# A change to a kernel

A Trainium2 kernel in Tile for eight cores. Each change is traced through the code before it is run; then its result is given, and at the end why.

## The inputs

From the reference program:

~~~python
kernel_name = 'mk_adaln_d1_jaxref_r4_c97d4c'
~~~

The reference program's inputs, by name, type and shape, before any split over the cores:

~~~text
L0_attn_x: bfloat16 [2, 2048, 256]
L0_attn_rms_mix_w: bfloat16 [256]
L0_attn_rms_ffn_w: bfloat16 [256]
L0_attn_Wg: bfloat16 [256, 256]
L0_attn_bg: bfloat16 [256]
L0_attn_Wv: bfloat16 [256, 256]
L0_attn_bv: bfloat16 [256]
L0_attn_Wd: bfloat16 [256, 256]
L0_attn_bd: bfloat16 [256]
L0_attn_W_gate: bfloat16 [768, 256]
L0_attn_W_up: bfloat16 [768, 256]
L0_attn_W_out: bfloat16 [256, 768]
L0_ffn_router_w: bfloat16 [256, 8]
L0_ffn_w1: bfloat16 [8, 256, 704]
L0_ffn_v1: bfloat16 [8, 256, 704]
L0_ffn_w2: bfloat16 [8, 704, 256]
L0_ffn_bias: bfloat16 [256]
L0_c: bfloat16 [2, 256]
L0_wmod: bfloat16 [256, 1536]
~~~

## The kernel

This version passes the check below.

~~~python
import numpy as np
from concourse import bass, mybir
from concourse.libnrt import ArmIdentity, get_dma_mask_from_physical
F32 = mybir.dt.float32
BF = mybir.dt.bfloat16
A = mybir.AluOpType
AF = mybir.ActivationFunctionType
ET = mybir.EngineType
X = mybir.AxisListType.X
G8 = [list(range(8))]
C = 160
R = C - 128
E0 = 3
def input_shard_spec():
    return {"L0_attn_x": ("core_a", ("core_b", "hbm"), None), "L0_c": ("core_a", None)}
def kernel(tc, ins, outs):
    nc = tc.nc
    pid = nc.gpsimd.partition_id()
    onehot = np.zeros((8, 8), np.float32)
    for r in range(8):
        if r % 4:
            onehot[r, r - 1] = 1.0
    onehot_d = nc.inline_tensor(onehot, name="carry_onehot")
    with tc.sbuf_pool(name="sb", bufs=1) as sb, tc.psum_pool(name="ps", bufs=1) as ps, \
            tc.tile_pool(name="dram", bufs=1, space=bass.MemoryType.DRAM) as dram, \
            tc.manual_schedule(engines={ET.PE, ET.Activation, ET.DVE, ET.SP}):
        body(tc, nc, ins, outs, pid, onehot_d, sb, ps, dram)
def body(tc, nc, ins, outs, pid, onehot_d, sb, ps, dram):
    V, S, P, T, Y = nc.vector, nc.scalar, nc.gpsimd, nc.tensor, nc.sync
    x_d = ins["L0_attn_x"]
    LNEXP = "natural_log_exp_and_others"
    def bank(tag, bufs, dt):
        return ps.tile([128, 512 if dt == F32 else 1024], dt, name=tag, tag=tag, bufs=bufs)
    def pH(dt=F32):
        return bank("pH", 4, dt)
    def pA(dt=F32):
        return bank("pA", 2, dt)
    def pY(dt=F32):
        return bank("pY", 2, dt)
    def fl(ap):
        return ap.rearrange("p a b -> p (a b)")
    cols = sb.tile([128, 1, 2], BF, name="cols")
    S.dma_start(out=cols[:, 0, :], in_=ins["L0_c"][0].rearrange("(k p) -> p k", p=128), allow_slow_non_contiguous=True)
    S.preload_act_table_set(LNEXP)
    x = sb.tile([128, 4, 256], BF, name="x")
    Y.dma_start(out=x[:], in_=x_d[0].rearrange("(j p) d -> p j d", p=128))
    wmod = sb.tile([128, 2, 1536], BF, name="wmod", tag="wm")
    wmd = ins["L0_wmod"].rearrange("(k p) n -> p k n", p=128)
    Y.dma_start(out=wmod[:, :, 0:512], in_=wmd[:, :, 0:512])
    wnat = {}
    for n in ("Wd", "Wg", "Wv"):
        wnat[n] = sb.tile([128, 2, 256], BF, name="n_" + n)
        Y.dma_start(out=wnat[n][:], in_=ins["L0_attn_" + n].rearrange("(c p) d -> p c d", p=128))
    names = [None, "L0_attn_rms_mix_w", "L0_attn_rms_ffn_w", "L0_attn_bg", "L0_attn_bv", "L0_attn_bd"]
    prow = sb.tile([10, 128], BF, name="prow")
    for i in range(1, 6):
        Y.dma_start(out=prow[i * 2 - 2:i * 2], in_=ins[names[i]].rearrange("(k p) -> k p", p=128))
    Y.dma_start(out=wmod[:, :, 512:1536], in_=wmd[:, :, 512:1536])
    identb = sb.tile([128, 128], BF, name="identb")
    identf = sb.tile([128, 128], F32, name="identf")
    onesb = sb.tile([128, 128], BF, name="onesb")
    trib = sb.tile([128, 128], BF, name="trib")
    iotar = sb.tile([128, C], BF, name="iotar")
    slot = sb.tile([128, 2], F32, name="slot")
    zer = sb.tile([128, 512], F32, name="zer")
    eps5 = sb.tile([128, 1], F32, name="eps5")
    eps6 = sb.tile([128, 1], F32, name="eps6")
    V.memset(eps5[:], 1e-5)
    V.memset(eps6[:], 1e-6)
    V.memset(onesb[:], 1.0)
    V.memset(identb[:], 1.0)
    V.memset(identf[:], 1.0)
    V.memset(trib[:], 1.0)
    V.memset(zer[:], 0.0)
    junk = sb.tile([128, 512], BF, name="junk")
    V.memset(junk[:], 0.0)
    P.affine_select(identf[:], identf[:], [[-1, 128]], A.is_equal, 0.0, base=0, channel_multiplier=1)
    P.affine_select(identb[:], identb[:], [[-1, 128]], A.is_equal, 0.0, base=0, channel_multiplier=1)
    ohm = sb.tile([128, 8], F32, name="ohm")
    P.dma_start(out=ohm[:], in_=onehot_d[bass.ds(pid, 1), :].to_broadcast([128, 8]))
    biasb = sb.tile([128, 256], BF, name="biasb")
    P.dma_start(out=biasb[:], in_=ins["L0_ffn_bias"][:].unsqueeze(0).to_broadcast([128, 256]))
    P.affine_select(trib[:], trib[:], [[1, 128]], A.is_gt, 0.0, base=0, channel_multiplier=-1)
    P.iota(iotar[:], [[1, C]], base=1, channel_multiplier=0, allow_small_or_imprecise_dtypes=True)
    P.iota(slot[:, 0:1], [[0, 1]], base=1, channel_multiplier=1, allow_small_or_imprecise_dtypes=True)
    for q in range(4):
        P.iota(slot[q * R:(q + 1) * R, 1:2], [[0, 1]], base=129, channel_multiplier=1, allow_small_or_imprecise_dtypes=True)
    for n in ("W_gate", "W_up"):
        wnat[n] = sb.tile([128, 6, 256], BF, name="n_" + n)
        Y.dma_start(out=wnat[n][:], in_=ins["L0_attn_" + n].rearrange("(c p) d -> p c d", p=128))
    wnat["W_out"] = sb.tile([128, 2, 768], BF, name="n_W_out")
    Y.dma_start(out=wnat["W_out"][:], in_=ins["L0_attn_W_out"].rearrange("(c p) d -> p c d", p=128))
    rwb = sb.tile([128, 2, 8], BF, name="rwb")
    Y.dma_start(out=rwb[:], in_=ins["L0_ffn_router_w"].rearrange("(k p) e -> p k e", p=128))
    w1 = sb.tile([128, 8, 2, 640], BF, name="w1")
    v1 = sb.tile([128, 8, 2, 640], BF, name="v1")
    wvt = sb.tile([128, 8, 2, 128], BF, name="wvt")
    w2 = sb.tile([128, 8, 5, 256], BF, name="w2")
    w2t = sb.tile([128, 8, 256], BF, name="w2t")
    def load_expert(e):
        for wt, n in ((w1, "w1"), (v1, "v1")):
            Y.dma_start(out=wt[:, e], in_=ins["L0_ffn_" + n][e, :, 0:640].rearrange("(k p) f -> p k f", p=128))
        if e % 4 == 0:
            for k in range(2):
                for o, n in ((0, "w1"), (64, "v1")):
                    Y.dma_start(out=wvt[:, e:e + 4, k, o:o + 64], in_=ins["L0_ffn_" + n][e:e + 4, k * 128:(k + 1) * 128, 640:704].rearrange("e p f -> p e f"))
            Y.dma_start(out=w2t[64:128, e:e + 4], in_=ins["L0_ffn_w2"][e:e + 4, 640:704].rearrange("e p d -> p e d"))
        Y.dma_start(out=w2[:, e], in_=ins["L0_ffn_w2"][e, 0:640].rearrange("(k p) d -> p k d", p=128))
    for e in range(E0):
        load_expert(e)
    def warm(n):
        pj = pH()
        for _ in range(n):
            T.matmul(pj[:], lhsT=onesb[:], rhs=junk[:], start=True, stop=True)
    sg0 = sb.tile([128, 2], F32, name="sg0")
    sc = sb.tile([128, 2], BF, name="sc")
    V.tensor_scalar(sg0[:], cols[:, 0, :], -1.0, 80.0, A.mult, A.min)
    S.activation(sg0[:], sg0[:], AF.Exp)
    st1 = sb.tile([128, 4, 6], F32, name="st1")
    mv1 = sb.tile([128, 4, 2], F32, name="mv1")
    rs1 = sb.tile([128, 4], F32, name="rs1")
    nm1 = sb.tile([128, 1], F32, name="nm1")
    z = sb.tile([128, 4, 256], F32, name="z", tag="s0")
    def stats(st, mv, j, src):
        V.bn_stats(st[:, j, :], src)
        V.bn_aggr(mv[:, j, :], st[:, j, :])
    def rstd(rs, mv, a, b):
        S.activation(rs[:, a:b], mv[:, a:b, 1], AF.Ln, bias=eps5[:])
        S.activation(rs[:, a:b], rs[:, a:b], AF.Exp, scale=-0.5)
    def zv(j):
        V.tensor_scalar(z[:, j, :], x[:, j, :], mv1[:, j, 0:1], rs1[:, j:j + 1], A.subtract, A.mult)
    for j in (0, 1):
        V.bn_stats(st1[:, j, :], x[:, j, :])
    for j in (0, 1):
        V.bn_aggr(mv1[:, j, :], st1[:, j, :])
    rstd(rs1, mv1, 0, 2)
    for j in (2, 3):
        V.bn_stats(st1[:, j, :], x[:, j, :])
    V.scalar_tensor_tensor(nm1[:], mv1[:, 0, 0:1], -1.0, rs1[:, 0:1], A.mult, A.mult)
    S.activation(z[:, 0, :], x[:, 0, :], AF.Identity, bias=nm1[:], scale=rs1[:, 0:1])
    for j in (2, 3):
        V.bn_aggr(mv1[:, j, :], st1[:, j, :])
    rstd(rs1, mv1, 2, 4)
    V.tensor_scalar(sg0[:], sg0[:], 1.0, None, A.add)
    V.reciprocal(sg0[:], sg0[:])
    zv(1)
    V.tensor_tensor(sc[:], sg0[:], cols[:, 0, :], A.mult)
    scb = sb.tile([128, 2, 128], BF, name="scb")
    P.tensor_copy(scb[:], sc[:].unsqueeze(2).to_broadcast([128, 2, 128]))
    pm = pY()
    def modcols(a, b):
        for j in range(a, b):
            for k in range(2):
                T.matmul(pm[:, j:j + 1], lhsT=wmod[:, k, j * 128:(j + 1) * 128], rhs=sc[:, k:k + 1], start=(k == 0), stop=(k == 1))
    warm(9)
    modcols(0, 4)
    warm(4)
    zv(2)
    zv(3)
    mod1 = sb.tile([128, 4], F32, name="mod1")
    ca1 = sb.tile([128, 2], F32, name="ca1")
    V.tensor_copy(mod1[:], pm[:, 0:4])
    V.tensor_scalar(ca1[:], mod1[:, 2:4], 1.0, None, A.add)
    sa = mod1[:, 0:2]
    h1T = sb.tile([128, 2, 512], F32, name="h1T", tag="s2")
    sq1 = sb.tile([128, 2, 512], BF, name="sq1", tag="sq")
    ptz = [pA(), pA()]
    for j in range(4):
        for k in range(2):
            T.transpose(ptz[k][:, j * 128:(j + 1) * 128], z[:, j, k * 128:(k + 1) * 128], identf[:])
    for k in range(2):
        S.activation(sq1[:, k, :], ptz[k][:], AF.Square, bias=sa[:, k:k + 1], scale=ca1[:, k:k + 1])
        q = 1 - k
        V.tensor_scalar(h1T[:, q, :], ptz[q][:], ca1[:, q:q + 1], sa[:, q:q + 1], A.mult, A.add)
    wT, ptw = {}, {}
    for n in ("Wd", "Wg", "Wv"):
        wT[n] = sb.tile([128, 2, 256], BF, name="t_" + n)
        ptw[n] = pH(BF)
        for k in range(2):
            for c in range(2):
                T.transpose(ptw[n][:, k * 256 + c * 128:k * 256 + (c + 1) * 128], wnat[n][:, c, k * 128:(k + 1) * 128], identb[:])
    pr1 = pH()
    def ssq(pr, sq):
        for k in range(2):
            T.matmul(pr[:], lhsT=onesb[:], rhs=sq[:, k, :], start=(k == 0), stop=(k == 1))
    rr = sb.tile([128, 512], F32, name="rr")
    def rms(pr):
        S.activation(rr[:], pr[:], AF.Ln, bias=eps6[:], scale=1.0 / 256)
        S.activation(rr[:], rr[:], AF.Exp, scale=-0.5)
    warm(2)
    T.matmul(pr1[:], lhsT=onesb[:], rhs=sq1[:, 0, :], start=True, stop=False)
    T.matmul(pr1[:], lhsT=onesb[:], rhs=sq1[:, 1, :], start=False, stop=True)
    rms(pr1)
    S.preload_act_table_set("sigmoid_and_others")
    colf = sb.tile([128, 6, 2], F32, name="colf")
    ptc = pH(BF)
    T.transpose(ptc[:, 0:10], prow[:], identb[0:10, 0:10])
    for n in ("Wd", "Wg", "Wv"):
        V.tensor_copy(fl(wT[n][:]), ptw[n][:, 0:512])
    V.tensor_copy(fl(colf[:, 1:6, :]), ptc[:, 0:10])
    modcols(4, 12)
    pgb = pY()
    for o in (512, 1280):
        for k in range(2):
            T.matmul(pgb[:, (o > 512) * 256:(o > 512) * 256 + 256], lhsT=scb[:, k, :], rhs=wmod[:, k, o:o + 256], start=(k == 0), stop=(k == 1))
    xn = sb.tile([128, 2, 512], BF, name="xn")
    for k in range(2):
        V.scalar_tensor_tensor(xn[:, k, :], h1T[:, k, :], colf[:, 1, k:k + 1], rr[:], A.mult, A.mult)
    mod2 = sb.tile([128, 8], F32, name="mod2")
    gsrc = sb.tile([128, 512], F32, name="gsrc")
    gt1 = sb.tile([128, 512], F32, name="gt1")
    gab = sb.tile([128, 512], F32, name="gab")
    gcol = sb.tile([128, 3, 2], F32, name="gcol")
    cb1 = sb.tile([128, 2], F32, name="cb1")
    rwx = sb.tile([128, 2, 3, 8], F32, name="rwx")
    rwh = sb.tile([128, 2, 3, 2, 8], BF, name="rwh")
    V.tensor_copy(mod2[:], pm[:, 4:12])
    sbm, ga = mod2[:, 2:4], gcol[:, 2, :]
    def clampg(t, u, src, eng):
        eng.tensor_scalar(t, src, 0.0, -0.5, A.is_ge, A.add)
        eng.tensor_tensor(u, src, t, A.mult)
        eng.tensor_scalar(u, u, 0.125, 4.0, A.max, A.mult)
        eng.tensor_tensor(u, u, t, A.mult)
    def pcol(c):
        return c.unsqueeze(2).to_broadcast([128, 2, 8])
    V.tensor_scalar(cb1[:], mod2[:, 4:6], 1.0, None, A.add)
    clampg(gcol[:, 0, :], gcol[:, 2, :], mod2[:, 0:2], V)
    P.tensor_tensor(rwx[:, :, 1, :], rwb[:], pcol(sbm), A.mult)
    P.tensor_tensor(rwx[:, :, 0, :], rwb[:], pcol(cb1[:]), A.mult)
    P.tensor_tensor(rwx[:, :, 2, :], rwx[:, :, 0, :], pcol(ga), A.mult)
    P.tensor_copy(rwh[:, :, :, 0, :], rwx[:])
    P.tensor_tensor(rwh[:, :, :, 1, :], rwx[:], rwh[:, :, :, 0, :], A.subtract)
    warm(3)
    hloc = sb.tile([128, 2, 512], F32, name="hloc", tag="s0")
    Pc = sb.tile([128, 2, 512], F32, name="Pc", tag="s3")
    av = sb.tile([128, 2, 512], F32, name="av", tag="s1")
    xs = sb.tile([128, 2, 512], F32, name="xs", tag="selT")
    acts = {}
    send = sb.tile([128, 4], F32, name="send")
    for n, m in (("Wd", 0), ("Wd", 1), ("Wg", 0), ("Wv", 0), ("Wg", 1), ("Wv", 1)):
        pg = pH()
        for k in range(2):
            T.matmul(pg[:], lhsT=wT[n][:, k, m * 128:(m + 1) * 128], rhs=xn[:, k, :], start=(k == 0), stop=(k == 1))
        t = sb.tile([128, 512], F32, name="act" + n, tag="act" + n, bufs=2)
        S.activation(t[:], pg[:], AF.Tanh if n == "Wv" else AF.Sigmoid, bias=colf[:, {"Wd": 5, "Wg": 3, "Wv": 4}[n], m:m + 1])
        acts[n, m] = t
        if n == "Wv":
            P.tensor_tensor(xs[:, m, :], acts["Wg", m][:], acts["Wv", m][:], A.mult)
        if (n, m) == ("Wd", 1):
            P.tensor_scalar(av[:, 1, :], t[:], 0.998, 0.001, A.mult, A.add)
    S.preload_act_table_set(LNEXP)
    S.activation(gsrc[:], pgb[:], AF.Copy)
    V.tensor_scalar(av[:, 0, :], acts["Wd", 0][:], 0.998, 0.001, A.mult, A.add)
    for m in range(2):
        V.tensor_tensor_scan(Pc[:, m, :], av[:, m, :], zer[:], 1.0, A.mult, A.add)
    V.tensor_copy(send[:, 0:2], Pc[:, :, 511])
    for m in range(2):
        V.tensor_tensor_scan(hloc[:, m, :], av[:, m, :], xs[:, m, :], 0.0, A.mult, A.add)
    V.tensor_copy(send[:, 2:4], hloc[:, :, 511])
    rec = sb.tile([128, 8, 4], F32, name="rec")
    with tc.collective(replica_groups=G8, shared_outs=[rec[:]], sems=1) as cc:
        inc = cc.remote_dma_broadcast_einops(rec[:], send[:], remote_sem=cc.sems[0], repeat="R p f -> S p R f")
        cc.wait_inc(cc.sems[0], inc, acquire=[rec[:]])
    hh = sb.tile([128, 2, 512], F32, name="hh", tag="s1")
    V.tensor_tensor(hh[:], h1T[:], hloc[:], A.add)
    gaB, gbB = gab[:, 0:256], gab[:, 256:512]
    gbias = sb.tile([128, 256], F32, name="gbias")
    for n in ("W_gate", "W_up"):
        wT[n] = sb.tile([128, 2, 768], BF, name="t_" + n)
        for k in range(2):
            pt = pH(BF)
            for c in range(6):
                T.transpose(pt[:, c * 128:(c + 1) * 128], wnat[n][:, c, k * 128:(k + 1) * 128], identb[:])
            S.activation(wT[n][:, k, :], pt[:, 0:768], AF.Copy)
    woT = sb.tile([128, 6, 264], BF, name="woT")
    wo1 = sb.tile([128, 6, 256], BF, name="wo1", tag="yv")
    for h in range(2):
        pt = pH(BF)
        for f in range(3):
            for c in range(2):
                T.transpose(pt[:, f * 256 + c * 128:f * 256 + (c + 1) * 128], wnat["W_out"][:, c, (h * 3 + f) * 128:(h * 3 + f + 1) * 128], identb[:])
        S.activation(fl(wo1[:, h * 3:h * 3 + 3, :]), pt[:, 0:768], AF.Copy)
    xT = sb.tile([128, 2, 512], BF, name="xT")
    pxt = pH(BF)
    for k in range(2):
        for j in range(4):
            T.transpose(pxt[:, k * 512 + j * 128:k * 512 + (j + 1) * 128], x[:, j, k * 128:(k + 1) * 128], identb[:])
    S.activation(fl(xT[:]), pxt[:], AF.Copy)
    pcs = pH()
    for k in range(2):
        T.matmul(pcs[:, 0:32], lhsT=onesb[:], rhs=rwh[:, k, 0:2].rearrange("p t h e -> p (t h e)"), start=(k == 0), stop=(k == 1))
    pwr = pH()
    for f in range(6):
        for c in range(2):
            T.matmul(pwr[:, f * 16:(f + 1) * 16], lhsT=wnat["W_out"][:, c, f * 128:(f + 1) * 128], rhs=rwh[:, c, 2].rearrange("p h e -> p (h e)"), start=(c == 0), stop=(c == 1))
    csc = sb.tile([128, 2, 8], F32, name="csc")
    wr = sb.tile([128, 6, 8], F32, name="wr")
    hin = sb.tile([128, 2], F32, name="hin")
    ss = sb.tile([128, 2, 8], F32, name="ss")
    sj = sb.tile([128, 2, 8], F32, name="sj")
    x1T = sb.tile([128, 2, 512], F32, name="x1T", tag="s2")
    sq2 = sb.tile([128, 2, 512], BF, name="sq2", tag="sq")
    V.memset(rec[:, 4, 0:2], 0.0)
    for m in range(2):
        V.tensor_tensor_scan(ss[:, m, :], rec[:, :, m], rec[:, :, 2 + m], 0.0, A.mult, A.add)
    V.tensor_tensor(sj[:], ss[:], ohm[:].unsqueeze(1).to_broadcast([128, 2, 8]), A.mult)
    V.reduce_sum(hin[:], sj[:], X)
    V.tensor_copy(w1[:, E0, 0, 0:2], hin[:])
    for e in range(E0, 8):
        load_expert(e)
    for m in range(2):
        V.scalar_tensor_tensor(x1T[:, m, :], Pc[:, m, :], hin[:, m:m + 1], hh[:, m, :], A.mult, A.add)
        S.activation(sq2[:, m, :], x1T[:, m, :], AF.Square)
    clampg(gt1[:], gab[:], gsrc[:], V)
    P.tensor_tensor(woT[:, 0:3, 0:256], wo1[:, 0:3, :], gaB.unsqueeze(1).to_broadcast([128, 3, 256]), A.mult)
    P.tensor_tensor(woT[:, 3:6, 0:256], wo1[:, 3:6, :], gaB.unsqueeze(1).to_broadcast([128, 3, 256]), A.mult)
    P.tensor_tensor(gbias[:], gbB, biasb[:], A.mult)
    pr2 = pH()
    ssq(pr2, sq2)
    rms(pr2)
    S.preload_act_table_set("silu_and_others")
    px = [(pA, pY)[j // 2]() for j in range(4)]
    for j in range(4):
        T.matmul(px[j][:, 0:256], lhsT=identb[:], rhs=x[:, j, :], start=True, stop=False)
        for k in range(2):
            for h in range(2):
                T.matmul(px[j][:, 256:264], lhsT=xT[:, k, j * 128:(j + 1) * 128], rhs=rwh[:, k, 0, h], start=False, stop=False)
    warm(4)
    xn2 = sb.tile([128, 2, 512], BF, name="xn2")
    for k in range(2):
        V.scalar_tensor_tensor(xn2[:, k, :], x1T[:, k, :], colf[:, 2, k:k + 1], rr[:], A.mult, A.mult)
    y1 = sb.tile([128, 2, 2, 512], BF, name="y1", tag="s3")
    for k in range(2):
        S.activation(y1[:, 0, k, :], x1T[:, k, :], AF.Identity, scale=ga[:, k:k + 1])
    V.reduce_sum(csc[:], pcs[:, 0:32].rearrange("p (t h e) -> p t e h", t=2, h=2), X)
    V.reduce_sum(wr[:], pwr[:, 0:96].rearrange("p (f h e) -> p f e h", f=6, h=2), X)
    V.tensor_scalar(csc[:, 0, :], csc[:, 0, :], -1.0, None, A.mult)
    V.tensor_copy(woT[:, :, 256:264], wr[:])
    for k in range(2):
        V.scalar_tensor_tensor(y1[:, 1, k, :], x1T[:, k, :], ga[:, k:k + 1], y1[:, 0, k, :], A.mult, A.subtract)
    hid = sb.tile([128, 6, 512], BF, name="hid")
    for f in range(6):
        pgt, pup = pH(), pH()
        for pt, n in ((pgt, "W_gate"), (pup, "W_up")):
            for k in range(2):
                T.matmul(pt[:], lhsT=wT[n][:, k, f * 128:(f + 1) * 128], rhs=xn2[:, k, :], start=(k == 0), stop=(k == 1))
        sg = sb.tile([128, 512], F32, name="sg", tag="actWd", bufs=2)
        S.activation(sg[:], pgt[:], AF.Silu)
        V.tensor_tensor(hid[:, f, :], sg[:], pup[:], A.mult)
    S.preload_act_table_set(LNEXP)
    for j in range(4):
        tk = slice(j * 128, (j + 1) * 128)
        for k in range(2):
            T.matmul(px[j][:, k * 128:(k + 1) * 128], lhsT=y1[:, 0, k, tk], rhs=identb[:], start=False, stop=False)
            for h, w in ((0, 0), (0, 1), (1, 0)):
                T.matmul(px[j][:, 256:264], lhsT=y1[:, h, k, tk], rhs=rwh[:, k, 0, w], start=False, stop=False)
    for j in range(4):
        for f in range(6):
            T.matmul(px[j][:, 0:264], lhsT=hid[:, f, j * 128:(j + 1) * 128], rhs=woT[:, f, :], start=False, stop=(f == 5))
    warm(5)
    st2 = sb.tile([128, 4, 6], F32, name="st2")
    mv2 = sb.tile([128, 4, 2], F32, name="mv2")
    rs2 = sb.tile([128, 4], F32, name="rs2")
    nm2 = sb.tile([128, 4], F32, name="nm2")
    lg = sb.tile([128, 4, 8], F32, name="lg")
    m8 = sb.tile([128, 4, 8], F32, name="m8")
    z2b = sb.tile([128, 4, 256], BF, name="z2b")
    x2b = sb.tile([128, 4, 256], F32, name="x2b", tag="s0")
    def r_bn(j):
        V.bn_stats(st2[:, j, :], px[j][:, 0:256])
    def r_ag(j):
        V.bn_aggr(mv2[:, j, :], st2[:, j, :])
        rstd(rs2, mv2, j, j + 1)
    def r_u(j):
        V.scalar_tensor_tensor(lg[:, j, :], csc[:, 0, :], mv2[:, j, 0:1], px[j][:, 256:264], A.mult, A.add)
    def r_nm(j):
        V.scalar_tensor_tensor(nm2[:, j:j + 1], mv2[:, j, 0:1], -1.0, rs2[:, j:j + 1], A.mult, A.mult)
    def r_lg(j):
        V.scalar_tensor_tensor(lg[:, j, :], lg[:, j, :], rs2[:, j:j + 1], csc[:, 1, :], A.mult, A.add)
    def r_z(j):
        S.activation(z2b[:, j, :], px[j][:, 0:256], AF.Identity, bias=nm2[:, j:j + 1], scale=rs2[:, j:j + 1])
    r_bn(0)
    r_ag(0)
    r_bn(1)
    r_u(0)
    r_nm(0)
    r_ag(1)
    r_z(0)
    r_bn(2)
    r_lg(0)
    r_u(1)
    r_nm(1)
    r_ag(2)
    r_z(1)
    V.max(m8[:, 0, :], lg[:, 0, :])
    r_bn(3)
    r_lg(1)
    r_u(2)
    r_ag(3)
    r_nm(2)
    r_lg(2)
    r_u(3)
    V.max(m8[:, 1, :], lg[:, 1, :])
    V.max(m8[:, 2, :], lg[:, 2, :])
    r_lg(3)
    r_z(2)
    V.max(m8[:, 3, :], lg[:, 3, :])
    Mb = sb.tile([128, 4, 8], BF, name="Mb")
    pg_ = sb.tile([128, 2, 8, 4], F32, name="pg_")
    ex = sb.tile([128, 4, 8], F32, name="ex")
    Z = sb.tile([128, 4], F32, name="Z")
    V.tensor_tensor(Mb[:], lg[:], m8[:, :, 1:2].to_broadcast([128, 4, 8]), A.is_ge)
    V.scalar_tensor_tensor(nm2[:, 3:4], mv2[:, 3, 0:1], -1.0, rs2[:, 3:4], A.mult, A.mult)
    r_z(3)
    V.tensor_tensor(ex[:], lg[:], m8[:, :, 0:1].to_broadcast([128, 4, 8]), A.subtract)
    pp = pH()
    T.matmul(pp[:, 0:32], lhsT=trib[:], rhs=fl(Mb[:]), start=True, stop=False)
    for i in range(3):
        for j in range(i + 1, 4):
            T.matmul(pp[:, j * 8:(j + 1) * 8], lhsT=onesb[:], rhs=Mb[:, i, :], start=False, stop=(i == 2))
    warm(1)
    S.activation(ex[:], ex[:], AF.Exp)
    S.preload_act_table_set("gelu_and_others")
    posv = pg_[:, 0].rearrange("p e j -> p j e")
    gatev = pg_[:, 1].rearrange("p e j -> p j e")
    V.scalar_tensor_tensor(posv, pp[:, 0:32].rearrange("p (j e) -> p j e", j=4), 1.0, Mb[:], A.add, A.mult)
    sel = sb.tile([128, 8, 4, C], BF, name="sel", tag="wm")
    def mksel(e):
        for j in range(4):
            V.tensor_scalar(sel[:, e, j, :], iotar[:], pg_[:, 0, e, j:j + 1], None, A.is_equal)
    def gather(e):
        pg = pA() if e else pH()
        for k in range(2):
            for j in range(4):
                T.matmul(pg[:, k * C:(k + 1) * C], lhsT=z2b[:, j, k * 128:(k + 1) * 128], rhs=sel[:, e, j, :], start=(j == 0), stop=(j == 3))
        hs = sb.tile([128, 2, C], BF, name="hs", tag="hs", bufs=2)
        for k in range(2):
            S.activation(hs[:, k, :], pg[:, k * C:(k + 1) * C], AF.Identity, bias=sbm[:, k:k + 1], scale=cb1[:, k:k + 1])
        return hs
    mksel(0)
    hs = gather(0)
    for j in range(4):
        S.activation(x2b[:, j, :], px[j][:, 0:256], AF.Copy)
    V.reduce_sum(Z[:], ex[:], X)
    V.reciprocal(Z[:], Z[:])
    V.tensor_tensor(ex[:], ex[:], Mb[:], A.mult)
    V.tensor_tensor(gatev, ex[:], Z[:].unsqueeze(2).to_broadcast([128, 4, 8]), A.mult)
    mksel(1)
    ptp = pH()
    T.transpose(ptp[0:64, 0:128], pg_[:].rearrange("p t e j -> p (t e j)"), identf[:])
    pgT = sb.tile([64, 128], BF, name="pgT")
    V.tensor_copy(pgT[:], ptp[0:64, 0:128])
    scr = dram.tile([2, 8, 512], BF, name="scr")
    Y.dma_start(out=scr[:].rearrange("t e (j p) -> (t e j) p", j=4), in_=pgT[:])
    def bcast(s):
        t = sb.tile([128, 2, 512], BF, name="pgB", tag="pgB", bufs=3)
        if s < 8:
            Y.dma_start(out=t[:], in_=scr[:, s, :].unsqueeze(0).to_broadcast([128, 2, 512]))
        else:
            for q in range(4):
                Y.dma_start(out=t[q * R:(q + 1) * R], in_=scr[:, (s - 8) * 4 + q, :].unsqueeze(0).to_broadcast([R, 2, 512]))
        return t
    order = [0, 1, 2, 3, 8, 4, 5, 6, 7, 9]
    pgB = {s: bcast(s) for s in order}
    for j in range(4):
        P.tensor_tensor(x2b[:, j, :], x2b[:, j, :], gbias[:], A.add)
    selT = sb.tile([128, 10, 512], BF, name="selT", tag="selT")
    yv = sb.tile([128, 10, 256], BF, name="yv", tag="yv")
    acc = [pA(), pY()]
    accj = [acc[j // 2][:, (j % 2) * 256:(j % 2) * 256 + 256] for j in range(4)]
    he = {}
    def up(e, half):
        pw, pv = pH(), pH()
        for i in range(3):
            f = half * 3 + i
            for pt, wt in ((pw, w1), (pv, v1)) if f < 5 else ((pw, wvt),):
                for k in range(2):
                    lhsT = wt[:, e, k, f * 128:f * 128 + 128] if f < 5 else wvt[:, e, k, :]
                    T.matmul(pt[:, i * C:(i + 1) * C], lhsT=lhsT, rhs=hs[:, k, :], start=(k == 0), stop=(k == 1))
        gl = sb.tile([128, 3 * C], BF, name="gl", tag="gl", bufs=3)
        n = (3 - half) * C
        S.activation(gl[:, 0:n], pw[:, 0:n], AF.Gelu)
        if half:
            S.activation(gl[64:128, n:n + C], pw[0:64, n:n + C], AF.Gelu)
        return pw, pv, gl
    def mul(e, half, pw, pv, gl):
        n = (3 - half) * C
        V.tensor_tensor(fl(he[e][:, half * 3:half * 3 + 3 - half, :]), gl[:, 0:n], pv[:, 0:n], A.mult)
        if half:
            V.tensor_tensor(he[e][64:128, 5, :], gl[64:128, n:n + C], pw[64:128, n:n + C], A.mult)
    def down(e):
        pt = pY()
        for f in range(6):
            if f < 5:
                T.matmul(pt[:, 0:256], lhsT=he[e][:, f, 0:128], rhs=w2[:, e, f, :], start=(f == 0), stop=False)
            else:
                T.matmul(pt[:, 0:256], lhsT=he[e][64:128, 5, 0:128], rhs=w2t[64:128, e, :], start=False, stop=True)
        return pt
    def downr(g, pt):
        for f in range(6):
            for q in range(4):
                e = g * 4 + q
                o = pt[q * R:(q + 1) * R, 0:256]
                if f < 5:
                    T.matmul(o, lhsT=he[e][:, f, 128:C], rhs=w2[:, e, f, :], start=(f == 0), stop=False, tile_position=(0, q * 32))
                else:
                    T.matmul(o, lhsT=he[e][64:128, 5, 128:C], rhs=w2t[64:128, e, :], start=False, stop=True, tile_position=(64, q * 32))
        return pt
    def ev(s, pt):
        V.tensor_tensor(yv[:, s, :], pt[:, 0:256], gbB, A.mult)
    def mkT(s):
        P.tensor_scalar(selT[:, s, :], pgB[s][:, 0, :], slot[:, s // 8:s // 8 + 1], None, A.is_equal)
        P.tensor_tensor(selT[:, s, :], selT[:, s, :], pgB[s][:, 1, :], A.mult)
    def comb(s, j):
        T.matmul(accj[j], lhsT=selT[:, s, j * 128:(j + 1) * 128], rhs=yv[:, s, :], start=(s == 0 and j % 2 == 0), stop=(s == 9 and j % 2 == 1))
    for s in order:
        mkT(s)
    for e in range(8):
        he[e] = sb.tile([128, 6, C], BF, name="he", tag="he", bufs=6)
        u0 = up(e, 0)
        hs_n = gather(e + 1) if e < 7 else None
        mul(e, 0, *u0)
        if e:
            pd = down(e - 1)
        if e < 6:
            mksel(e + 2)
        if e:
            ev(e - 1, pd)
        if e == 5:
            pd8 = downr(0, pA())
        if e > 1:
            for j in range(4):
                comb(e - 2, j)
        u1 = up(e, 1)
        mul(e, 1, *u1)
        if e == 5:
            ev(8, pd8)
        hs = hs_n
    for j in range(4):
        comb(6, j)
        comb(8, j)
    pd = down(7)
    ev(7, pd)
    pd = downr(1, pA())
    ev(9, pd)
    for j in range(4):
        comb(7, j)
    dst = sb.tile([128, 8, 4, 256], BF, name="dst", tag="w1")
    mine = sb.tile([128, 4, 256], BF, name="mine")
    o = outs[0].rearrange("b (q j p) d -> p (b q) j d", j=4, p=128)
    for j in range(4):
        comb(9, j)
    for j in range(4):
        V.tensor_tensor(mine[:, j, :], accj[j], x2b[:, j, :], A.add)
    with tc.collective(replica_groups=G8, shared_outs=[dst[:]], sems=4) as cc:
        for arm in tc.SwitchCoreId([ET.Pool], n=256):
            base = int(arm) - int(arm) % 8
            chip = [ArmIdentity(base + i, n=256) for i in range(8)]
            peers = {a.logical % 8: a.pa for a in chip}
            r, t = arm.logical % 8, peers[0]
            if r:
                for j in range(4):
                    cc.remote_dma(dst[:, r, j], mine[:, j], remote_sem=cc.sems[j], pid=t.pnc, routing_id=t.rid,
                                  dma_engine_mask=get_dma_mask_from_physical(arm.pa.phys, t.phys))
            else:
                cc.wait_entry_barrier(synchronizes=[dst[:]])
                tot = sum(bin(get_dma_mask_from_physical(peers[q].phys, t.phys)).count("1") for q in range(1, 8))
                for j in range(4):
                    cc.wait_inc(cc.sems[j], tot, acquire=[dst[:, 1:8, j]])
    ypid = Y.partition_id()
    Y.dma_start(out=o[:, 0], in_=mine[:], cond=(ypid == 0))
    for j in range(4):
        Y.dma_start(out=o[:, 1:8, j], in_=dst[:, 1:8, j], cond=(ypid == 0))
~~~

## The check

Each version is built for the chip and then run in the instruction-level simulator with its race detector on. The run must end, and the outputs must be finite and agree with the reference within bounds. A version can fail by a data race, a semaphore race, a deadlock, NaN or inf, wrong values, a read of memory that it has not written, or a refusal by the build. The simulator fills memory that was never written with NaN and refuses most reads of bytes that still belong to an earlier tile. Tile gives a tile its slot at its first write; tiles of one tag take their slots in the order in which the code first writes them, while other ready work may be reordered; a deadlock over slots is found when the kernel is built. The race detector takes semaphore waits and drains, with what follows from them, as order. Queue order serves between TensorE's matmuls and transposes, except in the row-tile case below; on another engine it does not order a compute instruction's write after an earlier compute instruction's read, whatever the distance. It also counts as data races, when nothing orders them, two engines on one PSUM bank and 32-partition quadrant, reads included; two matmuls from different row tiles of one tiling mode into one bank and quadrant; and two Pool instructions in which different Q7 cores both read or both write the same 16 partitions, the cores being counted from each operand's start partition. A wait on an engine's compute instruction covers its earlier compute instructions. Most reads of SBUF or PSUM bytes last written under another tensor's name are refused, padding included.

## Change 1, to the kernel above

~~~diff
--- before.py
+++ after.py
@@ -2,6 +2,7 @@
 from concourse import bass, mybir
 from concourse.libnrt import ArmIdentity, get_dma_mask_from_physical
 F32 = mybir.dt.float32
+I32 = mybir.dt.int32
 BF = mybir.dt.bfloat16
 A = mybir.AluOpType
 AF = mybir.ActivationFunctionType
@@ -418,6 +419,9 @@
     for i in range(3):
         for j in range(i + 1, 4):
             T.matmul(pp[:, j * 8:(j + 1) * 8], lhsT=onesb[:], rhs=Mb[:, i, :], start=False, stop=(i == 2))
+    pcn = pH()
+    for j in range(4):
+        T.matmul(pcn[:, 0:8], lhsT=onesb[:], rhs=Mb[:, j, :], start=(j == 0), stop=(j == 3))
     warm(1)
     S.activation(ex[:], ex[:], AF.Exp)
     S.preload_act_table_set("gelu_and_others")
@@ -445,6 +449,11 @@
     V.reciprocal(Z[:], Z[:])
     V.tensor_tensor(ex[:], ex[:], Mb[:], A.mult)
     V.tensor_tensor(gatev, ex[:], Z[:].unsqueeze(2).to_broadcast([128, 4, 8]), A.mult)
+    cmax = sb.tile([128, 1], F32, name="cmax")
+    cnt = sb.tile([128, 9], I32, name="cnt")
+    V.tensor_copy(cnt[:, 1:9], pcn[:, 0:8])
+    V.reduce_max(cmax[:], pcn[:, 0:8], X)
+    V.tensor_copy(cnt[:, 0:1], cmax[:])
     mksel(1)
     ptp = pH()
     T.transpose(ptp[0:64, 0:128], pg_[:].rearrange("p t e j -> p (t e j)"), identf[:])
@@ -515,6 +524,44 @@
         T.matmul(accj[j], lhsT=selT[:, s, j * 128:(j + 1) * 128], rhs=yv[:, s, :], start=(s == 0 and j % 2 == 0), stop=(s == 9 and j % 2 == 1))
     for s in order:
         mkT(s)
+    def overflow():
+        over = sb.tile([128, 8, 4], F32, name="over")
+        V.tensor_scalar(over[:], pg_[:, 0], float(C), None, A.is_gt)
+        V.tensor_tensor(over[:], over[:], pg_[:, 1], A.mult)
+        h2f = sb.tile([128, 2, 512], BF, name="h2f", tag="sq")
+        for k in range(2):
+            pt = pH(BF)
+            for j in range(4):
+                T.transpose(pt[:, j * 128:(j + 1) * 128], z2b[:, j, k * 128:(k + 1) * 128], identb[:])
+            S.activation(h2f[:, k, :], pt[:, 0:512], AF.Identity, bias=sbm[:, k:k + 1], scale=cb1[:, k:k + 1])
+        for e in range(8):
+            n_e = nc.values_load(cnt[0:1, 1 + e:2 + e], engines=[ET.PE, ET.Activation, ET.DVE], min_val=0, max_val=512)
+            with tc.If(n_e > C):
+                hef = []
+                for f in range(6):
+                    pw, pv = pH(), pH()
+                    for pt, wt in ((pw, w1), (pv, v1)) if f < 5 else ((pw, None),):
+                        for k in range(2):
+                            lhsT = wt[:, e, k, f * 128:f * 128 + 128] if f < 5 else wvt[:, e, k, :]
+                            T.matmul(pt[:], lhsT=lhsT, rhs=h2f[:, k, :], start=(k == 0), stop=(k == 1))
+                    gf = sb.tile([128, 512], BF, name="gf", tag="rr")
+                    if f % 2 == 0:
+                        hef.append(sb.tile([128, 2, 512], BF, name="hef", tag=("actWd", "actWg", "actWv")[f // 2], bufs=2))
+                    o = hef[f // 2][:, f % 2, :]
+                    if f < 5:
+                        S.activation(gf[:], pw[:], AF.Gelu)
+                        V.tensor_tensor(o, gf[:], pv[:], A.mult)
+                    else:
+                        S.activation(gf[64:128], pw[0:64], AF.Gelu)
+                        V.tensor_tensor(o[64:128], gf[64:128], pw[64:128], A.mult)
+                for j in range(4):
+                    pt = pH()
+                    for f in range(6):
+                        a = 0 if f < 5 else 64
+                        T.matmul(pt[:, 0:256], lhsT=hef[f // 2][a:128, f % 2, j * 128:(j + 1) * 128], rhs=w2[:, e, f, :] if f < 5 else w2t[64:128, e, :], start=(f == 0), stop=(f == 5))
+                    yo = sb.tile([128, 256], F32, name="yo", tag="s1")
+                    V.scalar_tensor_tensor(yo[:], pt[:, 0:256], over[:, e, j:j + 1], gbB, A.mult, A.mult)
+                    V.tensor_tensor(x2b[:, j, :], x2b[:, j, :], yo[:], A.add)
     for e in range(8):
         he[e] = sb.tile([128, 6, C], BF, name="he", tag="he", bufs=6)
         u0 = up(e, 0)
@@ -539,6 +586,9 @@
     for j in range(4):
         comb(6, j)
         comb(8, j)
+    n_max = nc.values_load(cnt[0:1, 0:1], engines=[ET.PE, ET.Activation, ET.DVE], min_val=0, max_val=512)
+    with tc.If(n_max > C):
+        overflow()
     pd = down(7)
     ev(7, pd)
     pd = downr(1, pA())
~~~

### Trace

1. Hunks in order.
   - `I32` is a new dtype name.
   - `pcn = pH()` adds one PSUM bank of tag pH (4 slots) and four matmuls into columns 0:8.
   - `cmax` [128,1] F32 and `cnt` [128,9] I32 are new SBUF tiles, written by three VectorE instructions that read `pcn`.
   - `overflow()` adds `over` and reuses tags: `h2f` on "sq", `gf` on "rr", `hef` on "actWd"/"actWg"/"actWv", `yo` on "s1". It takes pH banks, loads counts into registers, holds one `tc.If` per expert and updates `x2b`.
   - Before `down(7)`: a load of `cnt[0:1, 0:1]` and an outer `tc.If(n_max > C)` around `overflow()`.

2. The count itself. `T.matmul(pcn[:, 0:8], lhsT=onesb[:], rhs=Mb[:, j, :], start=(j == 0), stop=(j == 3))` runs for j = 0, 1, 2, 3. The first clears the bits of its own bank and the others add, as the Trainium skill's PSUM page describes for a group. `Mb` holds 0 or 1 in bf16, products accumulate in fp32, and every partition receives the eight expert totals, each at most 512. Does `start=True` disturb the group in `pp`? `pp` and `pcn` are two live tiles of tag pH, so they occupy different banks; it does not.

3. pH slots around `pcn`. In writing order: `pp`, `pcn`, the warm tile, the `pg` of `gather(0)`, then `ptp`, then `pw` and `pv` of `up(0, 0)`. With four slots, `ptp` can take the slot of `pp`, already read by `V.scalar_tensor_tensor(posv, ...)`. The next tile may need the slot of `pcn`, whose readers `V.tensor_copy(cnt[:, 1:9], pcn[:, 0:8])` and `V.reduce_max` stand on VectorE before `mksel(1)` and before the copy out of `ptp`. Could VectorE be blocked ahead of those reads? Its earlier work is `mksel(0)` and the `Z`/`ex`/`gatev` chain, none of which needs a pH tile later than `pg`. No slot cycle forms.

4. Operands of the new VectorE work. One PSUM input each, 4-byte, into SBUF. `cnt` columns 1:9 and 0:1 together cover all nine columns, and both loads read only those (`1 + e:2 + e` reaches 8:9 at e = 7). The fp32-to-int32 conversion is exact for whole numbers up to 512, and `min_val=0, max_val=512` holds.

5. Is the register load ordered after the write of `cnt`? It reads a pool tile on PE, Activation and DVE; Tile tracks tile accesses for engines and sequencers alike and emits the waits. The writes depend, through `pcn`, on `Mb`, written before the expert loop. Whether the loader accepts this operand is builder code not printed.

6. SBUF room. In bytes per partition: the expert weights `w1`, `v1`, `w2` are 3 × 20480, `wvt` and `w2t` 2 × 4096, giving 69632. Tag wm 10240 makes 79872. `x` and natural weights 14336: 94208. Constants (four matrices 1280, `iotar` 320, `zer` 2048, `junk` 1024, `biasb` 512): 99392. s0 to s3 16384, sq 2048, selT 10240, yv 5120: 133184. Six act slots 12288 and three gate tiles 6144: 151616. Transposed weights 9216 and `woT` 3168: 164000. `xT`, `xn`, `xn2`, `rr` 8192, `hid` 6144, `z2b` 2048, `pgB` 6144: 186528. hs 1280, gl 2880, he 11520: 202208. `mine`, `gbias`, `scb`, `pgT`, `pg_` 4096: 206304. Remaining small tiles, padded to 32 bytes, about 2560: 208864. Additions are 32 + 64 + 128 = 224, giving 209088 against about 212,800. Should "rr" not be the default tag of `rr`, `gf` adds 1024 and still fits.

7. Sizes and lives of reused tags. `h2f` is 2048 bytes, as `sq2`, last read by `ssq`. `hef` is 2 × 512 × 2 = 2048, as the activations; `sg` was last read building `hid`. `yo` is 1024 in a 4096 slot whose last tenant `hh` was read for `x1T`. `gf` is 1024 in the slot of `rr`, last read for `xn2`. No old tenant is read after the block.

8. Slots inside the block. For expert 0: f = 0 opens `hef[0]`, f = 2 `hef[1]`, f = 4 `hef[2]`, one per tag with two slots each; expert 1 takes the second slots, expert 2 waits for the matmuls of expert 0. `gf` has one slot: ScalarE writes, VectorE multiplies, then the next `gf`. At f = 5 `pv` is created but never written, so it takes no slot. pH holds at most two tiles per f, and one per j.

9. f = 5 by hand. `pw[:]` comes from `wvt`: rows 0:64 are the w1 tail, 64:128 the v1 tail. Gelu writes `gf[64:128]` from `pw[0:64]`, the multiply fills `o[64:128]`, and the down matmul starts at a = 64, matching `w2t[64:128, e, :]`. No unwritten half is read. The VectorE inputs are one SBUF and one PSUM, so the two-SBUF-quadrant hang does not arise.

10. Arithmetic if a branch is taken. `iotar` covers 1 to 160 and `slot` covers ranks 1:128 and 129:160, so positions above 160 get nothing on the main path. `over` is the gate where the position exceeds 160. `yo = pt * over * gbB` is added to `x2b`, which the final add reads. Nothing is doubled. Each `yo` waits for its predecessor's reader on VectorE.

11. Is the branch taken on the check's inputs? The version before has no fallback and agrees with the reference, which suggests no expert exceeds 160 tokens on any core. Then the load of `cnt[0:1, 0:1]` and the outer condition execute, and nothing of `overflow()` does. Later reads of `x2b` see bytes written under its own name by Pool's `gbias` adds, and `down(7)` and `downr(1, pA())` take pY and pA, not pH.

12. Effects across the block. The accumulators in `acc` are open in one pA and one pY bank; the block writes only pH banks, so their bits survive. `w1` is now read later, and `dst` on its tag has to wait for those reads. Pool and SP carry no instruction in the block, and nothing in it waits for something issued behind it: `x2b` depends on early Pool adds. No cycle.

13. Gelu and Identity sit after the gelu preload. Should the compiler place a load in the block, that costs time only.

14. No fault follows from the printed lines. The riskiest access is the register load of `cnt` on three engines followed by a conditional block inside the manual schedule; the `V.tensor_copy` pair into `cnt`, with Tile's tracking of that tile, closes it. The residual risk is a builder refusal or semaphore handling around the nested conditions, not visible here. The forecast is a pass.

Verdict before the run: it passes the check (chance of passing: 70 in 100).

### Result

The version passed the check.

## Why change 1 passed

A near version deadlocked:

~~~text
concourse.bass_interp.DeadlockException: Deadlock detected!
Tile dst_2280 (needed by I-2290, InstRemoteDMABroadcastHostgenTriggerAnt from kernel.py::606) is waiting for a slot of tag 'w1' of pool 'sb' (bufs=1); all of that tag's slots are held by w1_165.
Tile pA_1391 (needed by I-1306, BassTileConditionalBlock from kernel.py::568) is waiting for a slot of tag 'pA' (without tag= or offset=, a tile's tag is its name) of pool 'ps' (bufs=2); only 1 of that tag's slots is held (by pA_825), but this control-flow block can't start until as many are free as its body uses.
If the tiles on a line above must be live at the same time, raise bufs= for their tag or give some of them another tag.
[cut]
~~~

From that version to this one:

~~~diff
--- before.py
+++ after.py
@@ -556,5 +556,5 @@
                         V.tensor_tensor(o[64:128], gf[64:128], pw[64:128], A.mult)
                 for j in range(4):
-                    pt = pA()
+                    pt = pH()
                     for f in range(6):
                         a = 0 if f < 5 else 64
@@ -564,8 +564,4 @@
                     V.tensor_tensor(x2b[:, j, :], x2b[:, j, :], yo[:], A.add)
     for e in range(8):
-        if e == 7:
-            n_max = nc.values_load(cnt[0:1, 0:1], engines=[ET.PE, ET.Activation, ET.DVE], min_val=0, max_val=512)
-            with tc.If(n_max > C):
-                overflow()
         he[e] = sb.tile([128, 6, C], BF, name="he", tag="he", bufs=6)
         u0 = up(e, 0)
@@ -591,4 +587,7 @@
         comb(6, j)
         comb(8, j)
+    n_max = nc.values_load(cnt[0:1, 0:1], engines=[ET.PE, ET.Activation, ET.DVE], min_val=0, max_val=512)
+    with tc.If(n_max > C):
+        overflow()
     pd = down(7)
     ev(7, pd)
~~~

The risky point is the slot count that `tc.If(n_max > C)` needs, which in this version turns on `pt = pH()` in the down loop of `overflow()`.

The message states the rule: a control-flow block cannot start until as many slots of a tag are free as its body uses.

The near version wrote `pt = pA()` there. Tag pA has two slots. One stays held across the block, by the first tile of `acc = [pA(), pY()]`: every other pA tile written by then has its last reader issued before the block, while this one's last matmul is `comb(9, j)` and its last reader is the add into `mine`. The message names `pA_825` as the only holder and says the block still could not start, so the body counted for both slots. The accumulator is released only by work issued after the block, hence the cycle. The waiting `dst` line follows from it: `w1` is still to be read by the block's own matmuls and by `up(7, 0)` and `up(7, 1)` behind it, so its slot is not released.

With `pH()` the body asks for tag pH's four slots. No pH tile outlives the block's start: the last ones, from `up(7, 1)`, are read by Gelu and `mul(e, 1, *u1)`, issued earlier. The open accumulators sit in pA and pY, which the body does not touch. The block also moved from before `up(7, 0)` to after `comb(8, j)`; the accumulators are open at both places, so the move alone would not have freed the pA slot. Tile found the near version's cycle while building, so nothing reached a chip.

The trace in hindsight. The forecast was right. Step 12 comes closest: "the block writes only pH banks", and it checks that nothing in the block waits for later work. It uses this for the accumulators' bits, without the rule that the block needs its slots free at its start.

Step 14 puts the risk in the wrong place with "The riskiest access is the register load of `cnt`" and does not name slots: the near run failed on the body's count of pA slots. Step 8 counts pH tiles per f and per j, not against the slots free at the start. Step 1 is false in "three VectorE instructions that read `pcn`", and step 4 in "One PSUM input each": the third, `V.tensor_copy(cnt[:, 0:1], cmax[:])`, reads `cmax` in SBUF. Neither slip changes the outcome.

The sum in step 6 recounts to 206304 before small tiles; its 2560 for those is an estimate. Steps 5 and 11 rested on unseen builder code and on a guess about counts. The pass settles the doubts over the loads and the nested conditions at build; a taken branch is not shown.

To carry over. When a conditional block is put among open accumulators, count for each pool tag the slots its body uses (at most `bufs`) against those free at its start or held by tiles that the body itself uses, and, where they fall short, check that no other holder is released only by work issued after the block.
